# A change to a kernel

A Trainium2 kernel in raw Bass. Each change is traced through the code before it is run; then its result is given, and at the end why.

## The inputs

From the reference program:

~~~python
kernel_name = 'mk_xattn_ffn_d2_seqx_r4_fc6c06'
~~~

The reference program's inputs, by name, type and shape:

~~~text
x: float32 [128, 128, 256]
ctx_1024: float32 [128, 128, 256]
mask_1x1xSxS2_ik1: int32 [1, 1, 128, 128]
L0_xattn_w_q: float32 [256, 256]
L0_xattn_b_q: float32 [256]
L0_xattn_w_k: float32 [256, 256]
L0_xattn_b_k: float32 [256]
L0_xattn_w_v: float32 [256, 256]
L0_xattn_b_v: float32 [256]
L0_xattn_w_o: float32 [256, 256]
L0_xattn_b_o: float32 [256]
L0_ffn_Wg: float32 [256, 8]
L0_ffn_bg: float32 [8]
L0_ffn_W1: float32 [8, 256, 1024]
L0_ffn_b1: float32 [8, 1024]
L0_ffn_W2: float32 [8, 1024, 256]
L0_ffn_b2: float32 [8, 256]
L1_xattn_Wv: float32 [16, 16]
L1_xattn_Wk: float32 [16, 16]
L1_xattn_Wq: float32 [16, 16]
L1_xattn_Wo: float32 [256, 256]
L1_xattn_bo: float32 [256]
L1_ffn_W_fc: float32 [1024, 256]
L1_ffn_W_proj: float32 [256, 1024]
~~~

## The kernel

This version passes the check below. Parts that the changes do not touch are left out, as marked.

~~~python
from contextlib import ExitStack
import concourse.bass as bass
from concourse import mybir
F32 = mybir.dt.float32
F16 = mybir.dt.float16
BF16 = mybir.dt.bfloat16
I32 = mybir.dt.int32
U32 = mybir.dt.uint32
ALU = mybir.AluOpType
ACT = mybir.ActivationFunctionType
AX = mybir.AxisListType
P = 128
S = 128
# ... lines 14 to 16 left out
DK = D // HEADS
PAIR = 2
QB = HEADS // 2
# ... lines 20 to 23 left out
LN_X, CTX_X, W_X, QK_X, Y_X, H_X = 10, 6, 8, 6, 6, 6
PARTS = 3
CHUNKS = 4
CH = 4
M_X = 2 * QK_X
LOOP = 4
def p2(e):
    return float(2.0 ** e)
# ... lines 32 to 35 left out
        self.static = isinstance(base, int)
        self.no = base * LOOP + off
# ... lines 38 to 43 left out
    def wait(self, eng, unit, k=None):
        k = self.per if k is None else k
        v = unit.no * self.per + k
        if unit.static:
            if self.count is not None:
                v = min(v, self.count * self.per)
            if v <= 0:
                return
        eng.wait_ge(self.sem, v)
class DmaSig:
# ... lines 54 to 57 left out
    def wait(self, eng, unit):
        if unit.static and unit.no < 0:
            return
        eng.wait_ge(self.sems[unit.slot], (unit.turn + 1) * (16 * self.n))
def settle(eng, ticks):
    eng.sem_inc(ticks, 1)
def run_steps(eng, tasks, count, depth):
    peel = -(-(depth + 2) // LOOP) * LOOP
    if count <= peel:
        for s in range(count + depth):
            for lag, task in tasks:
                if 0 <= s - lag < count:
                    task(Unit(0, s - lag))
        return
    assert count % LOOP == 0
    for s in range(peel):
        for lag, task in tasks:
            if s - lag >= 0:
                task(Unit(0, s - lag))
    with eng.Fori(peel // LOOP, count // LOOP) as i:
        for k in range(LOOP):
            for lag, task in tasks:
                task(Unit(i, k - lag))
    for s in range(count, count + depth):
        for lag, task in tasks:
            if s - lag < count:
                task(Unit(0, s - lag))
class Bank:
    def __init__(self, users, count):
        self.users, self.count = users, count
        self.at = {u[0]: i for i, u in enumerate(users)}
    def wait(self, eng, name, unit):
        n = self.at[name]
        step = unit.off + self.users[n][1]
        for m in range(n - 1, n - 1 - 8 * len(self.users), -1):
            _, lag, freed, k = self.users[m % len(self.users)]
            before = Unit(unit.base, step + m // len(self.users) - lag)
            if unit.static and not 0 <= before.off < self.count:
                continue
            freed.wait(eng, before, k)
            return
class Kit:
    def __init__(self, nc, ctx, stage, whole=None):
        self.nc, self.ctx, self.stage, self.whole, self.sems = nc, ctx, stage, whole or self, []
    def sb(self, name, shape, dt):
        return self.ctx.enter_context(self.nc.sbuf_tensor(f"{self.stage}_{name}", shape, dt))
    def ps(self, name):
        return self.ctx.enter_context(self.nc.psum_tensor(f"{self.stage}_{name}", [P, 512], F32))
    def sem(self, name):
        self.whole.sems.append(self.nc.alloc_semaphore(name=f"{self.stage}_{name}"))
        return self.whole.sems[-1]
    def end_phase(self):
        self.nc.clear_and_free_semaphores(self.sems)
        self.nc.all_engine_barrier()
    def sig(self, name, per=1, count=None):
        return Sig(self.sem(name), per, count)
    def dsig(self, name, n=1):
        return DmaSig([self.sem(f"{name}_a"), self.sem(f"{name}_b")], n)
# ... lines 116 to 119 left out
def together(nc, *programs):
    with nc.Block() as block:
        for name in ("sync", "tensor", "scalar", "vector", "gpsimd"):
            def run(eng, parts=[p[name] for p in programs if name in p]):
                for part in parts:
                    part(eng)
            {"sync": block.sync, "tensor": block.tensor, "scalar": block.scalar, "vector": block.vector,
             "gpsimd": block.gpsimd}[name](run)
def constants(k):
# ... lines 129 to 138 left out
    def gpsimd(g):
# ... lines 140 to 142 left out
        for m in ("ident", "identb", "ident16"):
            g.affine_select(out=c[m][:, :], in_=c[m][:, :], compare_op=ALU.not_equal, fill=1.0, base=0,
                            pattern=[[-1, P]], channel_multiplier=1).then_inc(s, 1)
        n = 0
        for g0 in (0, 64):
            for part in range(PARTS):
                g.affine_select(out=sel1[:, :, 0], in_=sel1[:, :, 0], compare_op=ALU.not_equal, fill=1.0,
                                base=-(g0 + 16 * part), pattern=[[-1, HEADS]], channel_multiplier=1).then_inc(s_sel, 1)
                n += 1
                g.wait_ge(s_sel, n)
        g.memset(c["ones10"][:, :], p2(LN_X))
        g.memset(c["ones6"][:, :], p2(CTX_X))
# ... lines 155 to 159 left out
def weight_buffers(k, mats, rows):
    out = {}
    for name, w, tr in mats:
        n_out, n_in = w.shape if tr else w.shape[::-1]
        out[name] = tuple(k.sb(f"{name}_{x}", [P, n_in // P, n_out], F16) for x in ("hi", "lo"))
    for name, b in rows:
        out[name] = k.sb(f"{name}_rows", [2, b.shape[0] * b.shape[1]], F16)
    return out
def prepare_weights(kk, c, out, mats, rows):
    loads, turned, plain, biases, parts_of = [], [], [], [], {}
    bank = [kk.ps(f"prep_ps{i}") for i in range(2)]
    for name, w, tr in mats:
        r, n = w.shape
        hi, lo = out[name]
        raw = kk.sb(f"{name}_raw", [P, r // P, n], F32)
        loads.append((raw[:, :, :], w.rearrange("(b p) n -> p b n", p=P)))
        if tr:
            for ib in range(n // P):
                for ob in range(0, r // P, 4):
                    nb = min(4, r // P - ob)
                    at = slice(ob * P, (ob + nb) * P)
                    turned.append(([raw[:, ob + j, ib * P:(ib + 1) * P] for j in range(nb)], hi[:, ib, at],
                                   lo[:, ib, at], len(loads)))
        else:
            plain.append((raw[:, :, :], hi[:, :, :], lo[:, :, :], len(loads)))
    for name, b in rows:
        r, n = b.shape
        raw, parts = kk.sb(f"{name}_rawrow", [r, n], F32), kk.sb(f"{name}_parts", [r, 2, n], F16)
        loads.append((raw[:, :], b))
        biases.append((raw[:, :], parts[:, 0, :], parts[:, 1, :], len(loads)))
        parts_of[name] = parts
    s_ld, s_t, s_hi, s_lo, s_row = (kk.sem(f"prep_{x}") for x in ("ld", "t", "hi", "lo", "row"))
    def jobs():
        for n, (blocks, hi, lo, ld) in enumerate(turned):
            yield bank[n % 2][:, 0:len(blocks) * P], hi, lo, ld, n + 1
        for src, hi, lo, ld in plain + biases:
            yield src, hi, lo, ld, 0
    count = len(turned) + len(plain) + len(biases)
# ... lines 198 to 200 left out
    def place_rows(g):
        g.wait_ge(s_lo, count)
        moves = 0
        for name, b in rows:
# ... lines 205 to 210 left out
    def tensor(pe):
        pe.wait_ge(c["s_ident"], c["ident_ready"])
        for n, (blocks, hi, lo, ld) in enumerate(turned):
# ... lines 214 to 216 left out
            for j, x in enumerate(blocks):
                m = pe.transpose(bank[n % 2][:, j * P:(j + 1) * P], x, c["ident"][:, :])
            m.then_inc(s_t, 1)
    def scalar(act):
        act.wait_ge(s_ld, 16 * len(loads))
        for src, hi, lo, ld, t in jobs():
            if t:
                act.wait_ge(s_t, t)
            act.activation(hi, src, ACT.Copy, scale=p2(W_X)).then_inc(s_hi, 1)
    def vector(v):
        v.wait_ge(s_ld, 16 * len(loads))
        for n, (src, hi, lo, ld, t) in enumerate(jobs()):
# ... lines 229 to 235 stand in the diff
        self.st = [k.sb(f"{name}_st{i}", [P, PAIR, 6], F32) for i in range(2)]
        self.mv = [k.sb(f"{name}_mv{i}", [P, PAIR, 2], F32) for i in range(2)]
        self.ve = [k.sb(f"{name}_ve{i}", [P, PAIR], F32) for i in range(2)]
        self.rs = [k.sb(f"{name}_rs{i}", [P, PAIR], F32) for i in range(2)]
        self.xn = [k.sb(f"{name}_xn{i}", [P, PAIR, D], F32) for i in range(2)]
        self.s_st = k.sig(f"{name}_s_st", PAIR)
        self.s_mv = k.sig(f"{name}_s_mv", PAIR)
        self.s_ve = k.sig(f"{name}_s_ve")
        self.s_rs = k.sig(f"{name}_s_rs")
        self.s_xn = k.sig(f"{name}_s_xn", PAIR)
    def stats(self, v, u, x):
        s = u.slot
        self.s_rs.wait(v, u.back(2))
        for a in range(PAIR):
            v.bn_stats(self.st[s][:, a, :], x[:, a, :]).then_inc(self.s_st.sem, 1)
        for a in range(PAIR):
            self.s_st.wait(v, u, a + 1)
            settle(v, self.ticks_v)
            v.bn_aggr(self.mv[s][:, a, :], self.st[s][:, a, :]).then_inc(self.s_mv.sem, 1)
    def rstd(self, g, u):
# ... lines 256 to 258 left out
        settle(g, self.ticks_g)
        g.tensor_scalar(self.ve[s][:, :], self.mv[s][:, :, 1], EPS, p2(-2 * LN_X), ALU.add,
                        ALU.mult).then_inc(self.s_ve.sem, 1)
        self.s_ve.wait(g, u)
        g.tensor_tensor(self.rs[s][:, :], self.ve[s][:, :], self.c["minus_half"][:, :],
                        ALU.pow).then_inc(self.s_rs.sem, 1)
    def apply(self, v, u, x):
        s = u.slot
        self.s_rs.wait(v, u)
# ... lines 268 to 280 left out
def attention(nc, k0, c, w, io, n_seq, first, glog_top=None, idx_d=None):
    units = n_seq // PAIR
    exp_scale = p2(-2 * QK_X) * (DK ** -0.5 if first else D ** -0.5)
    x_in, x_out, h_out = (io["x"], io["x1"], io["h"]) if first else (io["x2"], io["x3"], io["h3"])
    ctx = ExitStack()
    with ctx:
        k = Kit(nc, ctx, f"{k0.stage}_loop", k0.whole)
        two = lambda name, shape, dt: [k.sb(f"{name}{i}", shape, dt) for i in range(2)]
# ... lines 289 to 296 left out
        kS = four("kS", [P, QB, PAIR * S], F16)
# ... lines 298 to 300 left out
        MAX = F16 if first else BF16
        m3 = two("m3", [P, PAIR, P], MAX)
# ... lines 303 to 313 left out
        qkd = [nc.dram_tensor(f"qk_scratch{int(first)}{i}", (4, D, PAIR * S), F16, kind="Internal").ap() for i in range(2)]
        md = [nc.dram_tensor(f"max_scratch{int(first)}{i}", (PARTS * HEADS, PAIR * S), F16, kind="Internal").ap()
              for i in range(2)]
        ring3 = [k.ps(f"ring{i}") for i in range(3)]
        sb_ = [k.ps(f"score{i}") for i in range(2)]
        tb = [k.ps(f"scoreT{i}") for i in range(2)]
        avb = k.ps("av")
        tag = "a" if first else "b"
        s_fill, s_ones = k.sem("s_fill"), k.sem("s_ones")
        ticks_v, ticks_g, ticks_s = (k.sem(f"ticks_{e}") for e in "vgs")
        ln0, ln1 = (Norm(k, f"{n}{tag}", c, ticks_v, ticks_g) for n in ("ln0", "ln1"))
# ... lines 325 to 330 left out
        s_tx, s_tc, s_xh, s_xl, s_ch, s_cl = g("s_tx"), g("s_tc"), g("s_xh"), g("s_xl"), g("s_ch"), g("s_cl")
        s_q, s_k, s_v, s_qh, s_ql, s_kh, s_kl, s_ve = (g(n) for n in "s_q s_k s_v s_qh s_ql s_kh s_kl s_vev".split())
        NC = PAIR * CHUNKS
        DEPTH = 7
        s_s, s_mx, s_st, s_e, s_av = (g(n, NC) for n in "s_s s_mx s_st s_e s_av".split())
        s_ye, s_yt, s_rec, s_yn = (g(n, PAIR) for n in "s_ye s_yt s_rec s_yn".split())
        s_m3, s_mt, s_mte = g("s_m3", 6 if first else 7), g("s_mt"), g("s_mte")
# ... lines 338 to 352 stand in the diff
                "t_c": (s_cl, 1), "gate": (s_gl, 1)}
        ring, bank_of = {}, {}
        for i, products in enumerate(shared):
            bank = Bank([(name, lag, *read[name]) for part in plan for lag, name in part if name in products], units)
            for name in products:
                ring[name], bank_of[name] = ring3[i], bank
        def lag_t(n):
            return 4 if n < t_first else 5
# ... lines 361 to 363 left out
        with nc.Block() as block:
            @block.sync
            def _(sp):
                def load(u):
                    s = u.slot
                    ln0.s_xn.wait(sp, u.back(2))
                    d_x.inc(sp.dma_start(xin[s][:, :, :], xv[u.no]), u)
                    (s_tc if first else s_ve).wait(sp, u.back(2))
                    d_c.inc(sp.dma_start(cin[s][:, :, :], cv[u.no]), u)
                def store_x1(u):
                    s_x1.wait(sp, u)
                    d_x1.inc(sp.dma_start(x1v[u.no], x1[u.slot][:, :, :]), u)
                def store_h(u):
                    s_hl.wait(sp, u)
                    s_hh.wait(sp, u)
                    d_h.inc(sp.dma_start(h_out[u.no], hT[u.slot][:, :, :, :]), u)
                def reload_x(u):
                    s_x1.wait(sp, u.back(2))
                    d_xr.inc(sp.dma_start(xr[u.slot][:, :, :], xv[u.no]), u)
                def store_ct(u):
                    s_cl.wait(sp, u)
                    s_ch.wait(sp, u)
                    d_ct.inc(sp.dma_start(io["ct"][u.no].rearrange("w (b p) n -> p w b n", p=P),
                                          cT[u.slot4][:, :, :, :]), u)
                def store_q(u):
                    s_ql.wait(sp, u)
                    settle(sp, ticks_s)
# ... lines 391 to 398 left out
                def stack(u, done, dst, parts):
                    for hh in range(2):
                        for i, part in enumerate(parts):
                            src = part.rearrange("(b h d) n -> h d b n", h=2, d=DK)[hh]
                            at = 64 * hh + DK * i
                            done.inc(sp.dma_start(dst[u.slot4][at:at + DK, :, :], src), u)
                def stack_q(u):
                    d_q.wait(sp, u)
                    s_st.wait(sp, u.back(4))
                    hi, lo = qkd[u.slot][0], qkd[u.slot][1]
# ... lines 409 to 416 stand in the diff
                        hi, lo = io["ct"][u.no][0], io["ct"][u.no][1]
                    s_st.wait(sp, u.back(4))
# ... lines 419 to 424 stand in the diff
                    d_m.wait(sp, u)
                    for hh in range(2):
                        src = md[u.slot].rearrange("(i h b) n -> h i b n", i=PARTS, h=2)[hh]
                        at = 64 * hh + 3 * DK
                        d_mp.inc(sp.dma_start(qS[u.slot4][at:at + PARTS, :, :], src), u)
                if first:
                    tasks = [(2, store_ct), (0, load), (2, store_q), (4, store_max), (2, store_k), (4, place_max),
                             (5, reload_x), (2, stack_q), (2, stack_k), (6, store_x1), (7, store_h)]
                else:
                    tasks = [(2, stack_k), (0, load), (6, store_x1), (2, store_q), (5, reload_x), (2, stack_q),
                             (6, store_h)]
                run_steps(sp, tasks, units, DEPTH)
                for s in range(2):
                    last = Unit(0, units - 2 + s)
                    d_x1.wait(sp, last)
                    d_h.wait(sp, last)
                    if first:
                        d_ct.wait(sp, last)
                if first:
                    sp.wait_ge(s_idx, 1)
                    sp.dma_start(idx_d, i8[0:n_seq, 0:2]).then_inc(s_idxd, 16)
# ... lines 446 to 456 stand in the diff
                    s_mt.wait(p, u.back(2))
                    settle(p, ticks_g)
                    part = [m3[s][:, :, 16 * i:16 * i + 16] for i in range(PARTS)]
                    n = [0]
                    def then(ins):
                        n[0] += 1
                        ins.then_inc(s_m3.sem, 1)
                        if n[0] < s_m3.per:
                            s_m3.wait(p, u, n[0])
                            settle(p, ticks_g)
                    then(p.tensor_scalar(nm[s][:, :, :], mx[s][:, :, :], -p2(-M_X) if first else -1.0, None, ALU.mult))
                    then(p.tensor_copy(part[0], nm[s][:, :, :]))
                    then(p.tensor_tensor(nm[s][:, :, :], nm[s][:, :, :], part[0], ALU.subtract))
                    then(p.tensor_copy(part[1], nm[s][:, :, :]))
                    then(p.tensor_tensor(nm[s][:, :, :], nm[s][:, :, :], part[1], ALU.subtract))
                    then(p.tensor_copy(part[2], nm[s][:, :, :]))
                    if not first:
                        then(p.tensor_copy(m3[s][:, :, 64:112], m3[s][:, :, 0:48]))
                def ctx_as_v(u):
                    d_c.wait(p, u)
                    s_av.wait(p, u.back(4))
                    settle(p, ticks_g)
                    p.tensor_copy(vx[u.slot4][:, :, :, 0:DK],
# ... lines 480 to 485 stand in the diff
                run_steps(p, [(4, maxima)] + tasks, units, DEPTH)
            @block.tensor
            def _(pe):
                ident = c["ident"][:, :]
                def free(name, u):
                    bank_of[name].wait(pe, name, u)
                def t_x(u):
                    ln0.s_xn.wait(pe, u)
                    free("t_x", u)
                    transpose_pair(pe, ring["t_x"], ln0.xn[u.slot], ident).then_inc(s_tx.sem, 1)
                def t_c(u):
                    d_c.wait(pe, u)
                    free("t_c", u)
                    transpose_pair(pe, ring["t_c"], cin[u.slot], ident).then_inc(s_tc.sem, 1)
# ... lines 500 to 533 left out
                def kk(u):
# ... lines 535 to 541 left out
                def score(n):
                    a, ch = n // CHUNKS, n % CHUNKS
                    hh, g4 = ch // 2, ch % 2
                    rows = slice(64 * hh, 64 * hh + 3 * DK)
                    at = slice(a * S, (a + 1) * S)
                    def go(u):
                        if n == 0:
                            d_stq.wait(pe, u)
                            d_stk.wait(pe, u)
                        s_mx.wait(pe, u, n - 1)
                        for j in range(CH):
                            b = 4 * g4 + j
                            m = pe.matmul(sb_[n % 2][:, j * S:(j + 1) * S], qS[u.slot4][rows, b, at],
                                          kS[u.slot4][rows, b, at], start=first or j == 0, stop=first,
                                          skip_group_check=not first)
                        if not first:
                            m = pe.matmul(sb_[n % 2][:, :], c["identb"][:, :], w["mask"][:, :], start=False, stop=True,
                                          skip_group_check=True)
                        m.then_inc(s_s.sem, 1)
                    return go
                def t_max(u):
                    s_m3.wait(pe, u)
                    free("t_max", u)
                    o = ring["t_max"][:, 0:S].bitcast(MAX)
                    for a in range(PAIR):
                        m = pe.transpose(o[:, a * S:(a + 1) * S], m3[u.slot][:, a, :], c["ident16" if first else "identb"][:, :])
                    m.then_inc(s_mt.sem, 1)
                def score_t(n):
                    a, ch = n // CHUNKS, n % CHUNKS
                    hh, g4 = ch // 2, ch % 2
                    rows = slice(64 * hh, 64 * hh + 3 * DK)
                    at = slice(a * S, (a + 1) * S)
                    def go(u):
                        s_e.wait(pe, u, n - 1)
                        (d_mp if first else s_mte).wait(pe, u)
                        o = tb[n % 2][:, :].rearrange("p (j n) -> p j n", j=CH)
                        if first:
                            rows_m = slice(64 * hh, 64 * hh + 3 * DK + PARTS)
                            for j in range(CH):
                                b = 4 * g4 + j
                                m = pe.matmul(o[:, j, :], kS[u.slot4][rows_m, b, at], qS[u.slot4][rows_m, b, at],
                                              start=True, stop=True)
                            m.then_inc(s_st.sem, 1)
                            return
                        for j in range(CH):
                            b = 4 * g4 + j
                            pe.matmul(o[:, j, :], kS[u.slot4][rows, b, at], qS[u.slot4][rows, b, at], start=j == 0,
                                      stop=False, skip_group_check=True)
                        pe.matmul(tb[n % 2][:, :], c["identb"][:, :], w["maskT"][:, :], start=False, stop=False,
                                  skip_group_check=True)
                        for j in range(CH):
                            m = pe.matmul(o[:, j, :], c["sel"][rows, 8 * hh + 4 * g4 + j, :], mT[u.slot][rows, a, :],
                                          start=False, stop=j == CH - 1, skip_group_check=True)
                        m.then_inc(s_st.sem, 1)
                    return go
                def av(n):
                    a, ch = n // CHUNKS, n % CHUNKS
                    hh, g4 = ch // 2, ch % 2
                    def go(u):
                        s_e.wait(pe, u, n + 1)
                        if n == 0 and u.static and u.no == 0:
                            pe.wait_ge(s_ones, len(vx))
                        if n == 0:
                            s_ve.wait(pe, u)
                        if ch == 0:
                            s_ye.wait(pe, u, a)
                        for j in range(CH):
                            head = 2 * (4 * g4 + j) + hh
                            m = pe.matmul(avb[32 * j:32 * j + 32, ch * S:(ch + 1) * S], vx[u.slot4][:, a, head, :],
                                          pt[n % 4][:, j, :], start=True, stop=True)
                        m.then_inc(s_av.sem, 1)
                    return go
                def y_rows(a):
                    def go(u):
                        s_ye.wait(pe, u, a + 1)
                        free(f"y{a}", u)
                        for ch in range(CHUNKS):
                            at = slice(ch * P, (ch + 1) * P)
                            m = pe.transpose(ring["y0"][:, at], yE[u.slot][:, a, at], ident)
                        m.then_inc(s_yt.sem, 1)
                    return go
                def t_y(u):
                    s_yn.wait(pe, u)
                    free("t_y", u)
                    transpose_pair(pe, ring["t_y"], yn[u.slot], ident).then_inc(s_y2.sem, 1)
# ... lines 627 to 630 left out
                def t_1(u):
                    ln1.s_xn.wait(pe, u)
                    free("t_1", u)
                    transpose_pair(pe, ring["t_1"], ln1.xn[u.slot], ident).then_inc(s_t1.sem, 1)
                def gate(u):
                    s_hl.wait(pe, u)
                    free("gate", u)
                    hi, lo = w["wg"]
                    for a in range(PAIR):
                        out = ring["gate"][:, a * EXP:(a + 1) * EXP]
                        at = slice(a * S, (a + 1) * S)
                        for kb in range(KB):
                            three_passes(pe, out, hT[u.slot][:, 0, kb, at], hT[u.slot][:, 1, kb, at], hi[:, kb, :],
                                         lo[:, kb, :], kb == 0, False)
                        m = pe.matmul(out, c["ones10"][:, 0:S], w["bg"][:, :], start=False, stop=True)
                    m.then_inc(s_g.sem, 1)
                make = {"t_x": t_x, "t_c": t_c, "q": q if first else fold_q, "k": kk, "v": vv, "t_max": t_max,
                        "y0": y_rows(0), "y1": y_rows(1), "t_y": t_y, "o": o, "t_1": t_1, "gate": gate}
                tasks = []
# ... lines 650 to 657 stand in the diff
                def hi_part(done, src, dst, after, freed, scale):
                    def go(u):
                        after.wait(act, u)
                        for f, ago in freed:
                            f.wait(act, u.back(ago))
                        act.activation(slot_of(dst, u)[:, 0, :, :], v4(src), ACT.Copy, scale=scale).then_inc(done.sem, 1)
                    return go
                hi_x = hi_part(s_xh, ring["t_x"][:, :], xT, s_tx, [(s_q, 2)], 1.0)
                hi_c = first and hi_part(s_ch, ring["t_c"][:, :], cT, s_tc, [(s_v, 4), (d_ct, 4)], p2(CTX_X))
                hi_y = hi_part(s_yh, ring["t_y"][:, :], yT, s_y2, [(s_o, 2)], p2(Y_X))
                hi_h = hi_part(s_hh, ring["t_1"][:, :], hT, s_t1, [(s_g, 2)] * first + [(d_h, 2)], 1.0)
                def hi_q(u):
                    s_q.wait(act, u)
                    d_q.wait(act, u.back(2))
                    act.activation(qk[u.slot][:, 0, :, :], v4(ring["q"][:, :]), ACT.Copy,
                                   scale=p2(QK_X - LN_X - W_X)).then_inc(s_qh.sem, 1)
                def hi_k(u):
                    s_k.wait(act, u)
                    d_k.wait(act, u.back(2))
                    act.activation(qk[u.slot][:, 2, :, :], v4(ring["k"][:, :]), ACT.Copy,
                                   scale=p2(QK_X - CTX_X - W_X)).then_inc(s_kh.sem, 1)
                def copy_v(u):
                    s_v.wait(act, u)
                    s_av.wait(act, u.back(4))
                    act.activation(vx[u.slot4][:, :, :, 0:DK],
                                   ring["v"][:, :].rearrange("p (a h d) -> p a h d", a=PAIR, d=DK), ACT.Copy,
                                   scale=p2(-CTX_X - W_X)).then_inc(s_ve.sem, 1)
                def copy_max(u):
                    s_mt.wait(act, u)
                    (d_m if first else s_st).wait(act, u.back(2))
                    act.activation(mT[u.slot][:, :, :], ring["t_max"][:, 0:S].bitcast(MAX).rearrange("p (a n) -> p a n", a=PAIR),
# ... lines 689 to 702 left out
                def copy_gate(u):
                    s_g.wait(act, u)
                    s_g8.wait(act, u.back(2))
                    act.activation(gl[u.slot][:, :, :], ring["gate"][:, 0:PAIR * EXP].rearrange("p (a n) -> p a n", a=PAIR),
                                   ACT.Copy, scale=p2(-LN_X - W_X)).then_inc(s_gl.sem, 1)
                if first:
                    items = [[(2, hi_q)], [(6, hi_y), (2, hi_k), (4, copy_max)], [(5, copy_y(0))], [(7, hi_h)],
                             [(1, hi_x)], [(2, copy_v)], [(5, copy_y(1)), (1, hi_c)], [(7, copy_gate)]]
                else:
                    items = [[], [(2, hi_q)], [(4, copy_max)], [(5, copy_y(1)), (1, hi_x)], [(6, hi_h)], [],
                             [(5, hi_y)], [(4, copy_y(0))]]
                tasks = []
                for part in range(NC):
                    n = (part + t_first) % NC
                    tasks += [(lag_t(n), expo(n))] + items[part]
                run_steps(act, tasks, units, DEPTH)
            @block.vector
            def _(v):
# ... lines 721 to 731 left out
                lo_x = lo_part(s_xl, ring["t_x"][:, :], xT, 0, s_xh, [(s_q, 2)], 1.0)
                lo_c = first and lo_part(s_cl, ring["t_c"][:, :], cT, 0, s_ch, [(s_v, 4), (d_ct, 4)], p2(CTX_X))
                lo_q = lo_part(s_ql, ring["q"][:, :], qk, 0, s_qh, [(d_q, 2)], p2(QK_X - LN_X - W_X))
                lo_k = first and lo_part(s_kl, ring["k"][:, :], qk, 2, s_kh, [(d_k, 2)], p2(QK_X - CTX_X - W_X))
                lo_y = lo_part(s_yl, ring["t_y"][:, :], yT, 0, s_yh, [(s_o, 2)], p2(Y_X))
                lo_h = lo_part(s_hl, ring["t_1"][:, :], hT, 0, s_hh, [(s_g, 2)] * first + [(d_h, 2)], 1.0)
                def norm0_stats(u):
                    d_x.wait(v, u)
                    ln0.stats(v, u, xin[u.slot])
                def norm0(u):
                    s_tx.wait(v, u.back(2))
                    ln0.apply(v, u, xin[u.slot])
                def add_x(u):
# ... lines 745 to 747 left out
                    v.scalar_tensor_tensor(out=x1[u.slot][:, :, :],
                                           in0=ring["o"][:, :].rearrange("p (a n) -> p a n", a=PAIR),
                                           scalar=p2(-Y_X - W_X), in1=xr[u.slot][:, :, :], op0=ALU.mult,
                                           op1=ALU.add).then_inc(s_x1.sem, 1)
                def norm1_stats(u):
                    s_x1.wait(v, u)
                    ln1.stats(v, u, x1[u.slot])
                def norm1(u):
# ... lines 756 to 767 left out
                def norm_y(a):
                    def go(u):
                        s_yt.wait(v, u, a + 1)
                        s_y2.wait(v, u.back(2))
                        y = ring["y0"][:, :].rearrange("p (h n) -> p h n", n=2 * DK)
                        v.reciprocal(rec[u.slot][:, a, :], y[:, :, DK]).then_inc(s_rec.sem, 1)
                        s_rec.wait(v, u, a + 1)
                        r = rec[u.slot][:, a, :].rearrange("p (hh b) -> p hh b", hh=2).unsqueeze(3)
                        v.tensor_tensor(yn[u.slot][:, a, :].rearrange("p (b hh d) -> p hh b d", hh=2, d=DK),
                                        y[:, :, 0:DK].rearrange("p (hh b) d -> p hh b d", hh=2),
                                        r.to_broadcast([P, 2, QB, DK]), ALU.mult).then_inc(s_yn.sem, 1)
                    return go
                def top(u):
                    s_gl.wait(v, u)
                    s_gt.wait(v, u.back(2))
                    settle(v, ticks_v)
                    for a in range(PAIR):
                        v.max(g8[u.slot][:, a, :], gl[u.slot][:, a, :]).then_inc(s_g8.sem, 1)
                    s_g8.wait(v, u)
                    if u.static and u.no == 0:
# ... lines 788 to 795 stand in the diff
                             [(5, norm_y(1))], [(6, lo_h), (0, norm0_stats)], [], [(5, lo_y), (0, norm0)], []]
                tasks = []
                for part in range(NC):
                    tasks += items[part] + [(3, row_max(part))]
                tasks += items[NC]
                run_steps(v, tasks, units, DEPTH)
def gates(kk, top, gate, n_seq):
    e, d = kk.sb("gate_e", [P, n_seq], F32), kk.sb("gate_d", [P, n_seq], F32)
    s = kk.sem("s_gate")
    def vector(v):
# ... lines 806 to 811 left out
        v.tensor_scalar(gate[:, :, 0], d[:, :], p2(-H_X - W_X), None, ALU.mult).then_inc(s, 1)
        v.wait_ge(s, 5)
        v.tensor_tensor(gate[:, :, 1], gate[:, :, 0], e[:, :], ALU.mult)
# ... lines 815 to 822 left out
def prepare_experts(kk, c, w, io, idx_d):
    SLOTS, HALVES = 4, 2
    jobs = []
    for e in range(EXP):
        for i in range(HALVES):
            at = slice(i * KB // HALVES, (i + 1) * KB // HALVES)
            jobs.append((io["L0_ffn_W1"][e].rearrange("(b p) n -> p b n", p=P)[:, at, :],
                         w["w1_hi"][:, e, at, :], w["w1_lo"][:, e, at, :]))
            at = slice(i * HB // HALVES, (i + 1) * HB // HALVES)
            jobs.append((io["L0_ffn_W2"][e].rearrange("(b p) n -> p b n", p=P)[:, at, :],
                         w["w2"][:, e, at, 0, :], w["w2"][:, e, at, 1, :]))
    raw = [kk.sb(f"expert_raw{i}", [P, KB * HID // HALVES], F32) for i in range(SLOTS)]
    b1r = kk.sb("b1_raw", [EXP * HB, P], F32)
    bank = kk.ps("b1_ps")
    s_ld = [kk.sem(f"expert_ld{i}") for i in range(SLOTS)]
    s_hi, s_lo, s_b, s_t, s_i = (kk.sem(f"expert_{x}") for x in ("hi", "lo", "b", "t", "i"))
    def view(i):
        return raw[i % SLOTS][:, :].rearrange("p (b n) -> p b n", b=jobs[i][1].shape[1])
    def sync(sp):
        sp.dma_start(b1r[:, :], io["L0_ffn_b1"].rearrange("e (b p) -> (e b) p", p=P)).then_inc(s_b, 16)
        sp.dma_start(w["idx"][:, :], idx_d.rearrange("(o t) n -> o (t n)", o=1)).then_inc(s_i, 16)
        for i, (src, hi, lo) in enumerate(jobs):
            if i >= SLOTS:
                sp.wait_ge(s_lo, i - SLOTS + 1)
            sp.dma_start(view(i), src).then_inc(s_ld[i % SLOTS], 16)
    def tensor(pe):
        pe.wait_ge(s_b, 16)
        pe.transpose(bank[:, 0:EXP * HB], b1r[:, :], c["ident"][0:EXP * HB, 0:EXP * HB]).then_inc(s_t, 1)
    def scalar(act):
        for i, (src, hi, lo) in enumerate(jobs):
            act.wait_ge(s_ld[i % SLOTS], 16 * (i // SLOTS + 1))
            act.activation(hi, view(i), ACT.Copy, scale=p2(W_X)).then_inc(s_hi, 1)
    def vector(v):
        v.wait_ge(s_t, 1)
        v.tensor_copy(w["b1"][:, :], bank[:, 0:EXP * HB])
        v.wait_ge(s_i, 16)
        v.tensor_scalar(w["idx"][:, :], w["idx"][:, :], EXP - 1, None, ALU.min)
        for i, (src, hi, lo) in enumerate(jobs):
            v.wait_ge(s_hi, i + 1)
            v.scalar_tensor_tensor(out=lo, in0=view(i), scalar=p2(W_X), in1=hi, op0=ALU.mult,
                                   op1=ALU.subtract).then_inc(s_lo, 1)
    return {"sync": sync, "tensor": tensor, "scalar": scalar, "vector": vector}
def read_experts(nc, eng, idx, u, first):
    at = idx[0:1, bass.ds(u.no * (2 * PAIR) + first, 2 * PAIR - first)]
    _, values = nc.values_load_multi_w_load_instructions(at, engines=[eng.engine], min_val=0, max_val=EXP - 1,
                                                           skip_runtime_bounds_check_because="VectorE has clamped them")
    return dict(enumerate(values, first))
def experts(nc, k0, c, w, io, n_seq, gate):
    units = n_seq // PAIR
    NC = PAIR * 2 * 2
    with ExitStack() as ctx:
        k = Kit(nc, ctx, f"{k0.stage}_loop", k0.whole)
        two = lambda name, shape, dt: [k.sb(f"{name}{i}", shape, dt) for i in range(2)]
# ... lines 876 to 886 left out
        s_m1, s_ge, s_hi, s_lo, s_m2 = (k.sig(f"m_{n}", NC) for n in "m1 ge hi lo m2".split())
# ... lines 888 to 890 left out
        with nc.Block() as block:
            @block.sync
            def _(sp):
                def load(u):
                    s_m1.wait(sp, u.back(2))
                    d_h.inc(sp.dma_start(hT[u.slot][:, :, :, :], io["h"][u.no]), u)
                    s_t.wait(sp, u.back(2))
                    d_x.inc(sp.dma_start(x1[u.slot][:, :, :], x1v[u.no]), u)
                def store(u):
                    s_x2.wait(sp, u)
                    d_o.inc(sp.dma_start(x2v[u.no], x2[u.slot][:, :, :]), u)
# ... lines 902 to 905 left out
            def _(pe):
                e_now, e_before = {}, {}
                def read(into, first):
                    def go(u):
                        into.update(read_experts(nc, pe, w["idx"], u, first))
# ... lines 911 to 948 left out
                tasks = [(1, read(e_now, 0))]
                for n in range(NC):
                    tasks.append((1, up(n)))
                    if n == 0:
                        tasks.append((2, read(e_before, PAIR)))
                    tasks.append((1, down(n - 3, e_now)) if n >= 3 else (2, down(n + NC - 3, e_before)))
                run_steps(pe, tasks, units, 3)
            @block.scalar
            def _(act):
# ... lines 958 to 960 left out
                def gelu(n):
                    a, ex, half = n // 4, n // 2 % 2, n % 2
                    def go(u):
# ... lines 964 to 966 left out
                        for j in range(4):
                            i = act.activation(hf[n % NH][:, j, :], hb_[n % 4][:, j * S:(j + 1) * S], ACT.Gelu,
                                               bias=w["b1"][:, bass.ds(e * HB + (4 * half + j), 1)],
                                               scale=p2(-LN_X - W_X))
# ... lines 971 to 974 left out
            def _(v):
                def split(n):
# ... lines 977 to 986 left out
                def add(a):
                    def go(u):
# ... lines 989 to 993 left out
                        for i in range(4):
                            ex, part = i // 2, i % 2
# ... lines 996 to 1003 left out
                tasks = []
# ... lines 1005 to 1015 left out
def prepare_shared_heads(kk, c, w, io):
# ... lines 1017 to 1023 left out
    s_z, s_ld, s_mk, s_pe, s_v, s_a = (kk.sem(f"sh_{x}") for x in ("z", "ld", "mk", "pe", "v", "a"))
# ... lines 1025 to 1048 left out
    def scalar(act):
        act.wait_ge(s_pe, 1)
        act.activation(w["wa"][0][:, 0, :], b1[:, 0:P], ACT.Copy, scale=p2(W_X)).then_inc(s_a, 1)
        act.wait_ge(s_pe, 3)
        act.activation(w["wo"][0][:, :, :], v4(b3[:, :]), ACT.Copy, scale=p2(W_X)).then_inc(s_a, 1)
    def vector(v):
# ... lines 1055 to 1065 left out
        v.scalar_tensor_tensor(out=w["wo"][1][:, :, :], in0=v4(b3[:, :]), scalar=p2(W_X),
# ... lines 1067 to 1072 left out
def spiking(nc, k0, c, w, io, n_seq):
# ... lines 1074 to 1076 left out
    with ExitStack() as ctx:
        k = Kit(nc, ctx, f"{k0.stage}_loop", k0.whole)
        two = lambda name, shape, dt: [k.sb(f"{name}{i}", shape, dt) for i in range(2)]
# ... lines 1080 to 1091 left out
        s_m1, s_r, s_q, s_hi, s_lo, s_m2 = (k.sig(f"p_{n}", NC) for n in "m1 r q hi lo m2".split())
# ... lines 1093 to 1096 left out
        with nc.Block() as block:
            @block.sync
            def _(sp):
                def load(u):
                    s_m1.wait(sp, u.back(2))
                    d_h.inc(sp.dma_start(hT[u.slot][:, :, :, :], io["h3"][u.no]), u)
                    s_out.wait(sp, u.back(2))
                    d_x.inc(sp.dma_start(x3[u.slot][:, :, :], x3v[u.no]), u)
                def store(u):
                    s_out.wait(sp, u)
                    d_o.inc(sp.dma_start(outv[u.no], out[u.slot][:, :, :]), u)
# ... lines 1108 to 1111 left out
            def _(pe):
# ... lines 1113 to 1125 left out
                def down(n):
                    def go(u):
# ... lines 1128 to 1131 left out
                        for j in range(2):
                            for a in range(PAIR):
# ... lines 1134 to 1137 left out
                                for i, (l, rr) in enumerate(((fh, hi), (fh, lo), (fl, hi))):
# ... lines 1139 to 1142 left out
                tasks = []
                for n in range(NC):
                    tasks.append((1, up(n)))
                    tasks.append((1, down(n - 2)) if n >= 2 else (2, down(n + NC - 2)))
                run_steps(pe, tasks, units, 3)
            @block.scalar
            def _(act):
                def relu(n):
                    def go(u):
                        s_m1.wait(act, u, n + 1)
                        s_q.wait(act, u.back(1), n + 1)
                        act.activation(r[n][:, :, :], v4(hb_[n][:, :]), ACT.Relu, scale=p2(-LN_X - W_X)).then_inc(s_r.sem, 1)
                    return go
                def square(n):
                    def go(u):
                        s_r.wait(act, u, n + 1)
                        s_m2.wait(act, u.back(1), n + 1)
                        act.activation(fh[n][:, :, :], r[n][:, :, :], ACT.Square, scale=p2(F_X // 2)).then_inc(s_hi.sem, 1)
                    return go
                def copy_y(u):
                    s_m2.wait(act, u)
                    s_out.wait(act, u.back(2))
                    act.activation(y[u.slot][:, :, :], yb[u.slot][:, :].rearrange("p (a n) -> p a n", a=PAIR), ACT.Copy,
                                   scale=p2(-F_X - W_X)).then_inc(s_y.sem, 1)
                tasks = []
                for n in range(NC):
                    tasks += [(1, relu(n)), (1, square(n))]
                    if n == 1:
                        tasks.append((2, copy_y))
                run_steps(act, tasks, units, 3)
# ... lines 1173 to 1182 left out
            def _(v):
                def low(n):
                    def go(u):
                        s_hi.wait(v, u, n + 1)
                        s_q.wait(v, u, n + 1)
                        v.scalar_tensor_tensor(out=fl[n][:, :, :], in0=q[n][:, :, :], scalar=p2(F_X), in1=fh[n][:, :, :],
# ... lines 1189 to 1218 left out
def build(nc, io, n_seq=128):
    with ExitStack() as ctx:
        k = Kit(nc, ctx, "all")
        for name in ("x1", "x2", "x3"):
            io[name] = nc.dram_tensor(f"{name}_scratch", (n_seq, S, D), F32, kind="Internal").ap()
        for name in ("h", "h3"):
            io[name] = nc.dram_tensor(f"{name}_scratch", (n_seq // PAIR, P, 2, KB, PAIR * S), F16, kind="Internal").ap()
        io["ct"] = nc.dram_tensor("ct_scratch", (n_seq // PAIR, 2, D, PAIR * S), F16, kind="Internal").ap()
        idx_d = nc.dram_tensor("idx_scratch", (n_seq, 2), U32, kind="Internal").ap()
        top = k.sb("top", [P, n_seq, 2], F32)
        gate = k.sb("gate", [P, n_seq, 2], F32)
        c, make_constants, make_selectors = constants(k)
        late_mats = [("wf", io["L1_ffn_W_fc"], True), ("wp", io["L1_ffn_W_proj"], True)]
        late_rows = [("bo", io["L1_xattn_bo"]), ("b2", io["L0_ffn_b2"])]
        w_late = weight_buffers(k, late_mats, late_rows)
        w_late.update(shared_head_buffers(k))
        with ExitStack() as c1:
            k1 = Kit(nc, c1, "phase1")
            mats = [("wq", io["L0_xattn_w_q"], True), ("wk", io["L0_xattn_w_k"], True), ("wv", io["L0_xattn_w_v"], True),
                    ("wo", io["L0_xattn_w_o"], True), ("wg", io["L0_ffn_Wg"], False)]
            biases = [("bq", io["L0_xattn_b_q"]), ("bk", io["L0_xattn_b_k"]), ("bv", io["L0_xattn_b_v"]),
# ... lines 1240 to 1247 stand in the diff
            k2 = Kit(nc, c2, "phase2")
            w = expert_buffers(k2, n_seq)
# ... lines 1250 to 1258 stand in the diff
            k3 = Kit(nc, c3, "phase3")
            attention(nc, k3, c, w_late, io, n_seq, False)
            k3.end_phase()
        with ExitStack() as c4:
            k4 = Kit(nc, c4, "phase4")
            spiking(nc, k4, c, w_late, io, n_seq)
_ROWS = ("L0_xattn_b_q", "L0_xattn_b_k", "L0_xattn_b_v", "L0_xattn_b_o", "L0_ffn_bg", "L1_xattn_bo")
def kernel(**inputs):
# ... lines 1267 to 1270 left out
    arrays, io = {}, {}
    short = {"ctx_1024": "ctx", "mask_1x1xSxS2_ik1": "mask"}
    for name, value in inputs.items():
        a = _np.ascontiguousarray(value)
# ... lines 1275 to 1278 left out
        io[key] = nc.dram_tensor(f"in_{key}", a.shape, mybir.dt.from_np(a.dtype), kind="ExternalInput").ap()
    n_seq = io["x"].shape[0]
    io["out"] = nc.dram_tensor("out_x", tuple(io["x"].shape), F32, kind="ExternalOutput").ap()
# ... lines 1282 to 1284 left out
~~~

## The check

Each version is built for the chip and then run in the instruction-level simulator with its race detector on. The run must end, and the outputs must be finite and agree with the reference within bounds. A version can fail by a data race, a semaphore race, a deadlock, NaN or inf, wrong values, a read of memory that it has not written, or a refusal by the build. The simulator fills memory that was never written with NaN and refuses most reads of bytes that still belong to an earlier tile. The race detector takes semaphore waits and drains, with what follows from them, as order. Queue order serves between TensorE's matmuls and transposes, except in the row-tile case below; on another engine it does not order a compute instruction's write after an earlier compute instruction's read, whatever the distance. It also counts as data races, when nothing orders them, two engines on one PSUM bank and 32-partition quadrant, reads included; two matmuls from different row tiles of one tiling mode into one bank and quadrant; and two Pool instructions in which different Q7 cores both read or both write the same 16 partitions, the cores being counted from each operand's start partition. A wait on an engine's compute instruction covers its earlier compute instructions. Most reads of SBUF or PSUM bytes last written under another tensor's name are refused, padding included.

## Change 1, to the kernel above

~~~diff
--- before.py
+++ after.py
@@ -229,7 +229,7 @@
             v.wait_ge(s_hi, n + 1)
             v.scalar_tensor_tensor(out=lo, in0=src, scalar=p2(W_X), in1=hi, op0=ALU.mult,
                                    op1=ALU.subtract).then_inc(s_lo, 1)
-    return {"sync": sync, "tensor": tensor, "scalar": scalar, "vector": vector}, {"gpsimd": place_rows}
+    return {"sync": sync, "tensor": tensor, "scalar": scalar, "vector": vector}, place_rows
 class Norm:
     def __init__(self, k, name, c, ticks_v, ticks_g):
         self.c, self.ticks_v, self.ticks_g = c, ticks_v, ticks_g
@@ -338,15 +338,16 @@
         s_y2, s_yh, s_yl, s_o, s_x1, s_t1, s_hh, s_hl = (g(n) for n in "s_y2 s_yh s_yl s_o s_x1 s_t1 s_hh s_hl".split())
         s_g, s_gl, s_g8, s_gt = g("s_g"), g("s_gl"), g("s_g8", PAIR), g("s_gt")
         s_idx, s_idxd = k.sem("s_idx"), k.sem("s_idxd")
+        AV = (0, "av")
         if first:
             t_first = 2
-            plan = [[(2, "q")], [(6, "t_y"), (2, "k"), (4, "t_max")], [], [(6, "o"), (7, "t_1")],
-                    [(5, "y0"), (1, "t_x")], [(2, "v")], [(1, "t_c")], [(5, "y1"), (7, "gate")]]
+            plan = [[AV, (2, "q")], [AV, (6, "t_y"), (2, "k"), (4, "t_max")], [AV], [(7, "t_1"), (6, "o"), AV],
+                    [AV, (5, "y0"), (1, "t_x")], [AV, (2, "v")], [AV, (1, "t_c")], [(7, "gate"), AV, (5, "y1")]]
             shared = (("t_y", "t_1", "y0", "y1"), ("k", "o", "v", "gate"), ("q", "t_max", "t_x", "t_c"))
         else:
             t_first = 5
-            plan = [[(6, "o")], [(5, "y0"), (2, "q")], [(4, "t_max")], [(1, "t_x")], [(5, "y1"), (6, "t_1")], [],
-                    [(5, "t_y")], []]
+            plan = [[AV, (6, "o")], [AV, (5, "y0"), (2, "q")], [AV, (4, "t_max")], [AV, (1, "t_x")],
+                    [AV, (5, "y1"), (6, "t_1")], [AV], [AV, (5, "t_y")], [AV]]
             shared = (("y0", "y1", "t_y"), ("o", "t_max", "t_x", "t_1"), ("q",))
         read = {"y0": (s_yn, 1), "y1": (s_yn, 2), "t_y": (s_yl, 1), "o": (s_x1, 1), "t_max": (s_mte, 1),
                 "t_x": (s_xl, 1), "t_1": (s_hl, 1), "q": (s_ql, 1), "k": (s_kl, 1), "v": (s_ve, 1),
@@ -409,8 +410,8 @@
                     stack(u, d_stq, qS, (hi, hi, lo))
                 def stack_k(u):
                     if first:
-                        if u.static and u.no == 0:
-                            sp.wait_ge(s_fill, len(m3) + 2 * len(kS))
+                        if u.static and u.no < len(kS):
+                            sp.wait_ge(s_fill, len(m3) + 2 * (u.no + 1))
                         d_k.wait(sp, u)
                         hi, lo = qkd[u.slot][2], qkd[u.slot][3]
                     else:
@@ -419,6 +420,7 @@
                     stack(u, d_stk, kS, (hi, lo, hi))
                 def store_max(u):
                     s_mte.wait(sp, u)
+                    settle(sp, ticks_s)
                     d_mp.wait(sp, u.back(2))
                     d_m.inc(sp.dma_start(md[u.slot][:, :], mT[u.slot][0:PARTS * HEADS, :, :]), u)
                 def place_max(u):
@@ -446,11 +448,11 @@
                     sp.wait_ge(s_idxd, 16)
             @block.gpsimd
             def _(p):
-                filled = [(t[:, :, :], 0.0) for t in m3]
-                filled += [(t[at:at + 32, :, :], p2(M_X)) for t in kS for at in (32, 96)] if first else []
-                for n, (t, value) in enumerate(filled):
+                def fill(t, value, n):
                     p.memset(t, value).then_inc(s_fill, 1)
-                    p.wait_ge(s_fill, n + 1)
+                    p.wait_ge(s_fill, n)
+                for n, t in enumerate(m3):
+                    fill(t[:, :, :], 0.0, n + 1)
                 def maxima(u):
                     s = u.slot
                     s_mx.wait(p, u)
@@ -480,6 +482,10 @@
                                   cin[u.slot][:, :, :].rearrange("p a (h d) -> p a h d", d=DK)).then_inc(s_ve.sem, 1)
                 def rstd0(u):
                     ln0.rstd(p, u)
+                    if first and u.static and u.no < len(kS):
+                        ln0.s_rs.wait(p, u)
+                        for n, at in enumerate((32, 96), len(m3) + 2 * u.no + 1):
+                            fill(kS[u.no][at:at + 32, :, :], p2(M_X), n)
                 def rstd1(u):
                     ln1.rstd(p, u)
                 tasks = [(0, rstd0), (6, rstd1)] if first else [(6, rstd1), (2, ctx_as_v), (0, rstd0)]
@@ -650,8 +656,10 @@
                 for part in range(NC):
                     n = (part + t_first) % NC
                     before = (n - 1) % NC
-                    tasks += [(lag_t(n), score_t(n)), (4 if before < t_first - 1 else 5, av(before))]
-                    tasks += [(lag, make[name]) for lag, name in plan[part]] + [(3, score(part))]
+                    after_scores = (4 if before < t_first - 1 else 5, av(before))
+                    tasks.append((lag_t(n), score_t(n)))
+                    tasks += [after_scores if item == AV else (item[0], make[item[1]]) for item in plan[part]]
+                    tasks.append((3, score(part)))
                 run_steps(pe, tasks, units, DEPTH)
             @block.scalar
             def _(act):
@@ -788,8 +796,8 @@
                         v.max_index(i8[:, :], g8[0][:, 0, :], gl[0][:, 0, :]).then_inc(s_idx, 1)
                     v.tensor_copy(glog_top[:, bass.ts(u.no, PAIR), :], g8[u.slot][:, :, 0:2]).then_inc(s_gt.sem, 1)
                 if first:
-                    items = [[(7, norm1)], [(2, lo_q), (6, lo_y)], [(2, lo_k)], [(0, norm0_stats), (6, add_x)],
-                             [(7, lo_h), (6, norm1_stats), (5, norm_y(0))], [(1, lo_x), (0, norm0)], [],
+                    items = [[(7, norm1)], [(2, lo_q), (6, lo_y)], [(2, lo_k)], [(7, lo_h), (0, norm0_stats), (6, add_x)],
+                             [(6, norm1_stats), (5, norm_y(0))], [(1, lo_x), (0, norm0)], [],
                              [(1, lo_c), (5, norm_y(1))], [(7, top)]]
                 else:
                     items = [[(6, add_x)], [(6, norm1_stats), (5, norm_y(0))], [(2, lo_q), (6, norm1)], [(1, lo_x)],
@@ -1240,8 +1248,8 @@
                       ("bo", io["L0_xattn_b_o"]), ("bg", io["L0_ffn_bg"])]
             w = weight_buffers(k1, mats, biases)
             with ExitStack() as tmp:
-                together(nc, make_constants, *prepare_weights(Kit(nc, tmp, "prep1", k1), c, w, mats, biases),
-                         make_selectors)
+                split, place_rows = prepare_weights(Kit(nc, tmp, "prep1", k1), c, w, mats, biases)
+                together(nc, make_constants, split, make_selectors, {"sync": place_rows})
             attention(nc, k1, c, w, io, n_seq, True, top, idx_d)
             k1.end_phase()
         with ExitStack() as c2:
@@ -1250,9 +1258,9 @@
             w["b2"] = w_late["b2"]
             with ExitStack() as tmp:
                 kk = Kit(nc, tmp, "prep2", k2)
-                split, rows = prepare_weights(kk, c, w_late, late_mats, late_rows)
+                split, place_rows = prepare_weights(kk, c, w_late, late_mats, late_rows)
                 together(nc, gates(kk, top, gate, n_seq), split, prepare_shared_heads(kk, c, w_late, io),
-                         prepare_experts(kk, c, w, io, idx_d), rows)
+                         prepare_experts(kk, c, w, io, idx_d), {"gpsimd": place_rows})
             experts(nc, k2, c, w, io, n_seq, gate)
             k2.end_phase()
         with ExitStack() as c3:
~~~

### Trace

1. Hunks in the diff's order.
- `prepare_weights` returns the bare function `place_rows` (`s_lo`, `s_row`).
- `AV = (0, "av")` enters both plans. In the first plan part 3 becomes t_1, o, AV and part 7 becomes gate, AV, y1 (the ring banks and `avb`).
- `stack_k` waits for `len(m3) + 2 * (u.no + 1)` on `s_fill` for units 0 to 3.
- `store_max` gains `settle(sp, ticks_s)`.
- The Pool prologue fills only `m3`; `rstd0` fills `kS[u.no]`, partitions 32..63 and 96..127, after waiting on `ln0.s_rs`.
- The PE task list puts `after_scores` where AV stands.
- On VectorE, `lo_h` moves from items[4] to the front of items[3].
- Phase 1 runs `place_rows` on sync, phase 2 on gpsimd.

2. Does AV disturb the bank chains? `Bank([... for part in plan for lag, name in part if name in products])` drops "av". Ring 0 is still t_y(6), t_1(7), y0(5), y1(5). Ring 1 is k(2), o(6), v(2), gate(7). Ring 2 is q, t_max, t_x, t_c. In part 3 the swapped items t_1 and o sit in different banks, so each chain keeps its order. No bank wait changes its target.

3. PE order in the second plan: AV stands first in all eight parts, giving score_t, av, products, score, which is the old list. Each part of either plan has exactly one AV, so all eight av tasks remain.

4. First plan, part 3: n = 5, before = 4. The order is score_t(5), t_1 (lag 7), o (lag 6), av(4) (lag 5), score(3). Can t_1 stall av(4) for ever? t_1 needs `ln1.s_xn` of unit s-7, from `norm1` in items[0], and its ring predecessor t_y, freed by `lo_y` in items[1]. Those need PE parts 0 and 1 only. o needs the yT halves of unit s-6 and `s_kl` from `lo_k`, items[2]. In front of items[3] stand row_max(0..2), which need score(0..2), all issued by part 2. Then av(4) has a = 1, ch = 0 and waits `s_ye` k = 1, from copy_y(0) in ACT items[2]; that needs four av, the last being av(3) in part 2. No edge runs back to part 3.

5. VectorE items[3] now starts with `lo_h`, waiting `s_hh`. `hi_h` is ACT items[3], behind expo(5), which needs score_t(5), issued before t_1. `hi_h` needs `s_t1`, and t_1 precedes both o and av(4). So `lo_h` finishes without `add_x` or `norm0_stats`. `norm0_stats` comes next, and Pool's rstd0 waits for it before rstd1, whose `norm1_stats` is items[4]: same order as before. y0 in part 4 needs `s_hl` of lag 7, now available sooner, and `norm_y(0)` follows it. No cycle.

6. Part 7: n = 1, before = 0, lag 4. The order is score_t(1), gate (lag 7), av(0), y1 (lag 5). gate needs `s_hl` (step 5) and v's release `s_ve`, from `copy_v` in ACT items[5], which waits `s_av` of unit s-6. av(0) of unit s-4 waits `s_e` 1, from expo(0) in ACT part 6, and `s_ye` k = 0, that is 2(s-4). y1 of unit s-5 waits 2(s-5)+2, the same number. copy_y(1), ACT items[6], needs av(7), issued in part 6. `copy_gate` comes after gate. Closed.

7. Is any write-after-read order lost with the moves? The new first-part `t_1` write is held by its own `free`. `hT` writes carry `(s_g, 2)` and `(d_h, 2)` in both halves. `x1[slot]` written by `add_x(s-6)` was read by norm1(s-8). The opening waits of `add_x` are left out, but in either order `o(s-6)` follows t_1(s-8), which waited `ln1.s_xn`. For `avb`, the `s_ye` wait at ch == 0 travels inside av itself, so ACT's reads are ordered before the PE's rewrite.

8. Tail and start: at s = 0 all PE tasks with lag above 0 are skipped. With 64 units, peel = 12, the loop runs 12..63, and the tail s = 64..70 drops finished units. t_1 of unit 63 comes at s = 70, where o's lag gives unit 64, skipped; `Bank.wait` passes over out-of-range users when static. Closed.

9. `kS` fills. m3 takes `s_fill` to 1, 2. rstd0(0): `enumerate((32, 96), 3)` gives 3, 4; unit 1 gives 5, 6; unit 3 gives 9, 10. `stack_k` waits 4, 6, 8, 10: matching. rstd0 has lag 0 and units 0..3 fall within the static peel; for register units `u.static` is false and stops the test. `stack_k` of unit u runs at step u+2, so its fill precedes it without a cycle. `kS[u.no]` is `slot4` for 0..3.

10. Is a row of `kS` read unwritten? `score_t` reads rows 0..50 and 64..114. Rows 0..47 and 64..111 come from the stack DMAs, 48..50 and 112..114 from the fill. The fill covers 32..47 as well, and the DMA overwrites those after the `s_fill` wait. The path to the PE is memset, `s_fill`, sync, DMA, `d_stk`, score. Value 2^12 fits F16. In the mask attention neither branch runs, and m3 is still filled before maxima.

11. Pool cores: a memset starting at partition 32 or 96 assigns cores differently from a 128-partition op. The Trainium skill's GPSIMD page says consecutive Pool instructions are no barrier between the Q7 cores. In front stands `ln0.s_rs.wait(p, u)`, fulfilled by rstd's last instruction and covering the earlier ones, maxima's last copy included. After each memset `p.wait_ge(s_fill, n)` follows, so the next Pool instruction starts behind it. `s_rs` and `s_fill` are raised by Pool alone, so no foreign increment can satisfy either wait.

12. `settle` in `store_max` is an extra increment of `ticks_s` on sync; no printed line waits on `ticks_s`, and it is cleared with the phase. It removes no wait.

13. `place_rows` on sync in phase 1: it comes after all weight loads, so it cannot hold them back, and of sync's own work `g.wait_ge(s_lo, count)` needs only loads already issued. The moves' lines are left out; parts and rows are both F16, so no cast forces the Pool queue, as the Trainium skill's DMA page would demand for a cast. On gpsimd the removed wait stood behind the constants. The printed Pool code for `sel1` carries its own `s_sel` waits; the body of `make_selectors` is left out. Both call sites unpack two values and pass dictionaries.

14. Weighing: no printed line yields a cycle, a missing order or an unwritten read. The riskiest new access is the partial-partition memset of `kS` inside the step loop, closed by `ln0.s_rs.wait(p, u)` in front, `p.wait_ge(s_fill, n)` behind, and the per-unit count in `stack_k`. The remaining doubt is the hidden body of `place_rows` and the selectors. The forecast is a pass.

Verdict before the run: it passes the check (chance of passing: 87 in 100).

### Result

The version passed the check.

## Why change 1 passed

A near version failed with a data race:

~~~text
RaceCondition: Serialization hazard (Pool instruction with Q7 core 2 writing SBUF partitions 32-47 then Pool instruction with Q7 core 0 writing SBUF partitions 32-47): the earlier instruction is Pool instruction #26 and engine Pool is only synchronized with Pool instructions through #25 when the current instruction issues; two Q7 cores both reading, or both writing, the same 16 SBUF partitions at the same time can corrupt data and hang the Pool engine (seen on trn2 hardware). Make the Pool engine wait for the earlier instruction's completion before it issues the current one.
Earlier instruction:
[cut]
~~~

From that version to this one:

~~~diff
--- before.py
+++ after.py
@@ -484,4 +484,5 @@
                     ln0.rstd(p, u)
                     if first and u.static and u.no < len(kS):
+                        ln0.s_rs.wait(p, u)
                         for n, at in enumerate((32, 96), len(m3) + 2 * u.no + 1):
                             fill(kS[u.no][at:at + 32, :, :], p2(M_X), n)
~~~

The place most easily broken is `rstd0`, where memsets of `kS[u.no][at:at + 32, :, :]` now follow `ln0.rstd(p, u)` on Pool. The last instruction of `rstd` is the `ALU.pow` `tensor_tensor` into `self.rs[s][:, :]`. That tensor starts at partition 0, so Q7 core 2 writes partitions 32-47. The first memset starts at partition 32, so core 0 writes the same sixteen.

The deciding rule comes from the message: two Pool instructions in which different Q7 cores both write the same 16 partitions need a completion wait between them. The GPSIMD page supports it, saying that consecutive Pool instructions are no barrier between the cores.

The near version lacked only `ln0.s_rs.wait(p, u)`. Its message reports core 2, then core 0, on partitions 32-47, with #26 not covered and Pool synchronized through #25. The pair is likely the `pow` and the first memset. `self.s_ve.wait(g, u)` covers everything up to the instruction before the `pow`, which fits #25.

In the passing version the `s_rs` wait covers the `pow`, and `p.wait_ge(s_fill, n)` in `fill` covers each memset before the next Pool instruction. The counts 3 to 10 match the waits 4, 6, 8 and 10 in `stack_k`, so the fills also precede the stacking DMAs. The pass was in the simulator; a chip run is not run.

The trace in hindsight. The forecast was right. Step 11 decided it: it raised the Q7 core mapping of a memset starting at 32 or 96 and closed it with the `s_rs` wait in front and the `s_fill` wait behind.

One detail there is false: "maxima's last copy included". The fills run for units 0 to 3 at steps 0 to 3, while `maxima` has lag 4 and first runs at step 4, so no such copy stands before them. The earlier instruction that matters is the `pow` of `rstd`.

Step 12 and step 13 rested partly on left-out lines: uses of `ticks_s`, the moves in `place_rows` and `make_selectors`. The pass settles those doubts for the simulator's check only. The recounted `s_fill` values in step 9 hold.

To carry over. When a Pool memset on a partial partition range is moved behind a full-height Pool instruction, map both operands to Q7 cores from their start partitions and look for a wait on the last preceding instruction, not on the one before it.
